# A change to a kernel

A Trainium2 kernel in raw Bass. Each change is traced through the code before it is run; then its result is given, and at the end why.

## The inputs

The reference program's inputs, by name, type and shape:

~~~text
L0_attn_X: float32 [2, 1024, 128]
L0_attn_Wq: float32 [8, 8]
L0_attn_Wk: float32 [8, 8]
L0_attn_Wv: float32 [8, 8]
L0_attn_Wo: float32 [128, 128]
L0_attn_bo: float32 [128]
L0_ffn_w_gate: float32 [128, 8]
L0_ffn_b_gate: float32 [8]
L0_ffn_W1: float32 [8, 128, 512]
L0_ffn_b1: float32 [8, 512]
L0_ffn_W2: float32 [8, 512, 128]
L0_ffn_b2: float32 [8, 128]
L1_attn_W_attn: float32 [128, 384]
L1_attn_b_attn: float32 [384]
L1_attn_W_proj: float32 [128, 128]
L1_attn_b_proj: float32 [128]
L1_attn_bias_table: float32 [32, 16]
L1_ffn_W_gate: float32 [128, 8]
L1_ffn_b_gate: float32 [8]
L1_ffn_W1: float32 [8, 128, 128]
L1_ffn_b1: float32 [8, 128]
L1_ffn_W2: float32 [8, 128, 128]
L1_ffn_b2: float32 [8, 128]
L2_attn_Wq: float32 [128, 128]
L2_attn_bq: float32 [128]
L2_attn_Wk: float32 [128, 128]
L2_attn_bk: float32 [128]
L2_attn_Wv: float32 [128, 128]
L2_attn_bv: float32 [128]
L2_attn_Wo: float32 [128, 128]
L2_attn_bo: float32 [128]
L2_ffn_w_gate: float32 [352, 128]
L2_ffn_w_up: float32 [352, 128]
L2_ffn_w_down: float32 [128, 352]
L3_attn_ln_w: float32 [128]
L3_attn_ln_b: float32 [128]
L3_attn_Wh: float32 [128, 512]
L3_attn_bh: float32 [512]
L3_attn_Wqk: float32 [128, 128]
L3_attn_bqk: float32 [128]
L3_attn_qk_w: float32 [4, 128]
L3_attn_qk_b: float32 [4, 128]
L3_attn_rel_table: float32 [32]
L3_attn_Wout: float32 [256, 128]
L3_attn_bout: float32 [128]
L3_ffn_attn_mask: bool [512, 512]
L3_ffn_Wg: float32 [128, 16]
L3_ffn_Wq: float32 [16, 128, 64]
L3_ffn_bq: float32 [16, 64]
L3_ffn_Wkv: float32 [16, 128, 128]
L3_ffn_bkv: float32 [16, 128]
L3_ffn_Wo: float32 [16, 64, 128]
L3_ffn_bo: float32 [128]
L3_ffn_ln_g: float32 [128]
L3_ffn_ln_b: float32 [128]
~~~

## The kernel

This version passes the check below. Parts that the changes do not touch are left out, as marked.

~~~python
from contextlib import ExitStack
import numpy as np
import concourse.bass as bass
from concourse import mybir
F32 = mybir.dt.float32
BF16 = mybir.dt.bfloat16
I32 = mybir.dt.int32
ALU = mybir.AluOpType
ACT = mybir.ActivationFunctionType
AX = mybir.AxisListType
P = 128
BATCH = 2
SEQ = 1024
TOK = BATCH * SEQ
NT = TOK // P
BT = SEQ // P
HEADS = 16
HD = P // HEADS
PARTS = 3
CHUNKS = 4
CT = NT // CHUNKS
PAIRS = ((0, 0), (0, 1), (0, 2), (1, 0), (1, 1), (2, 0))
NP_ = len(PAIRS)
ROWS = HD * NP_
SROWS = ROWS + 2
VW = 32
QUAD = 4
# ... lines 28 to 31 left out
NEAR = 2 * P
EXPERTS = 8
# ... lines 34 to 36 left out
ERW = 2 * MLP * P + MLP + P
AHEAD = 6
MAGIC = 1.5 * 2.0 ** 23
class Order:
    def __init__(self, nc, ctx, eng, name):
        self.eng, self.sem, self.n, self.base = eng, nc.alloc_semaphore(name), 0, None
# ... lines 43 to 62 left out
def norm_phase(nc, S, name):
    xn = S.xn
    with nc.cleanup_on_exit(), ExitStack() as ctx:
        sb = lambda n, s, d=F32: ctx.enter_context(nc.sbuf_tensor(f"{name}_{n}", s, d))
        sem = lambda n: nc.alloc_semaphore(f"{name}_{n}")
# ... lines 68 to 73 left out
        var_ready, std_ready, xn_ready, turned, copied = (
            sem(n) for n in ("var_ready", "std_ready", "xn_ready", "turned", "copied"))
        block = ctx.enter_context(nc.Block())
        @block.vector
        def _(dve):
# ... lines 79 to 85 left out
            last.then_inc(var_ready, 1)
            dve.wait_ge(std_ready, 1)
            own.step(nc.vector.reciprocal(rstd[:], std[:]))
            for t in range(NT):
                nc.vector.tensor_scalar(xn[:, t, 0:P], S.x[:, t, :], mv[:, t, 0:1], rstd[:, t:t + 1],
                                        ALU.subtract, ALU.mult).then_inc(xn_ready, 1)
        @block.scalar
        def _(act):
            act.wait_ge(var_ready, 1)
            nc.scalar.activation(std[:], mv[:, :, 1], ACT.Sqrt, bias=eps[:]).then_inc(std_ready, 1)
            for g in range(NT // 4):
                act.wait_ge(turned, g + 1)
# ... lines 98 to 101 left out
        def _(pe):
            for g in range(NT // 4):
                pe.wait_ge(xn_ready, 4 * g + 4)
                for t in range(4 * g, 4 * g + 4):
                    last = nc.tensor.transpose(tp[:, g, t % 4, :], xn[:, t, 0:P], S.ident[:])
                last.then_inc(turned, 1)
def front_phase(nc, S, name, layer, xn, loads=None):
    with nc.cleanup_on_exit(), ExitStack() as ctx:
        sb = lambda n, s, d=F32: ctx.enter_context(nc.sbuf_tensor(f"{name}_{n}", s, d))
        sem = lambda n: nc.alloc_semaphore(f"{name}_{n}")
        W = CT * P
        E = EXPERTS
        first = loads is not None
# ... lines 115 to 119 left out
        full = sb("full", [P, 2, W])
        rest = sb("rest", [P, 2, W])
        parts = sb("parts", [P, 2, 2, PARTS, W], BF16)
        v = S.vo[:, 1:, :].rearrange("p q s -> p (q s)").rearrange("p (b h t c) -> p b h t c", b=BATCH, h=HEADS, t=BT)
        tp = ctx.enter_context(nc.psum_tensor(f"{name}_tp", [P, 2, 512], F32))
        ps = ctx.enter_context(nc.psum_tensor(f"{name}_ps", [P, 3, 512], F32))
        pv = ctx.enter_context(nc.psum_tensor(f"{name}_pv", [P, 2, 512], F32))
        gp = ctx.enter_context(nc.psum_tensor(f"{name}_gp", [P, 512], F32))
        x_loaded = [sem(f"x_loaded{c}") for c in range(CHUNKS)]
        stored = [sem(f"stored{i}") for i in range(2)]
        (weights_loaded, gate_loaded, zeroed, ones_set, ones_loaded, eps_set, var_ready, std_ready, xn_ready, turned,
         copied, proj, evac, rest_ready, mid_ready, split, v_proj, v_done, v_filled, gated, shifted, exped, picked,
         totalled, total_kept, ranked, routed) = (sem(n) for n in (
            "weights_loaded", "gate_loaded", "zeroed", "ones_set", "ones_loaded", "eps_set", "var_ready", "std_ready",
            "xn_ready", "turned", "copied", "proj", "evac", "rest_ready", "mid_ready", "split", "v_proj", "v_done",
            "v_filled", "gated", "shifted", "exped", "picked", "totalled", "total_kept", "ranked", "routed"))
        if first:
            ones_row = sb("ones_row", [2, SEQ], BF16)
            logit, expo, tie, pick, within = (sb(n, [P, NT, E]) for n in ("logit", "expo", "tie", "pick", "within"))
            mx = sb("mx", [P, 5, NT])
            total = sb("total", [P, P])
            count, blocks, end, start = (sb(n, [P, E]) for n in ("count", "blocks", "end", "start"))
            past = sb("past", [P, NB, E])
            which = sb("which", [P, NB])
            slot = sb("slot", [P, NT])
            picks = pick[:].rearrange("p t e -> p (t e)")
        scale = 1.0 / np.sqrt(P) if layer == 0 else 1.0 / np.sqrt(HD)
        block = ctx.enter_context(nc.Block())
        @block.tensor
        def _(pe):
            if first:
                pe.wait_ge(weights_loaded, 32)
                pe.wait_ge(gate_loaded, 48)
            for c in range(CHUNKS + 1):
                if c < CHUNKS:
                    pe.wait_ge(xn_ready, CT * (c + 1))
# ... lines 156 to 159 left out
                    last.then_inc(turned, 1)
# ... lines 161 to 164 left out
                for side in range(2):
                    j = 2 * k + side
                    if j >= 3:
                        pe.wait_ge(evac, j - 2)
# ... lines 169 to 183 left out
            if first:
# ... lines 185 to 193 left out
        def _(act):
            if first:
                act.dma_start(S.ident[:], loads["ident"]).then_inc(weights_loaded, 16)
                act.dma_start(S.wt0[:], loads["qkv0"]).then_inc(weights_loaded, 16)
                act.dma_start(S.gate_w[:, 0, :], loads["L0_ffn_w_gate"]).then_inc(gate_loaded, 16)
                act.dma_start(S.gate_b[:, 0, :], rows_bcast(loads["L0_ffn_b_gate"], P)).then_inc(gate_loaded, 16)
                act.dma_start(S.ranks[:], loads["ranks"]).then_inc(gate_loaded, 16)
            def deviation(c):
# ... lines 202 to 212 stand in the diff
                k = c - 1
# ... lines 214 to 225 stand in the diff
                        nc.scalar.activation(full[:, j % 2, :], ps[:, j % 3, :], ACT.Copy, scale=by)
                        nc.scalar.activation(to, ps[:, j % 3, :], ACT.Copy, scale=by).then_inc(evac, 1)
                    else:
# ... lines 229 to 234 stand in the diff
                act.wait_ge(totalled, 1)
                nc.scalar.copy(total[:], tp[:, 0, 0:P]).then_inc(total_kept, 1)
        @block.vector
        def _(dve):
            own = Order(nc, ctx, dve, f"{name}_dve")
# ... lines 240 to 245 stand in the diff
                if first:
                    dve.wait_ge(x_loaded[c], 16)
                for t in range(CT * c, CT * (c + 1)):
                    own.done(nc.vector.bn_stats(stats[:, t, :], S.x[:, t, :]))
                own.settle()
                for t in range(CT * c, CT * (c + 1)):
                    last = nc.vector.bn_aggr(mv[:, t, :], stats[:, t, :])
                last.then_inc(var_ready, 1)
            def normalise(c):
                dve.wait_ge(std_ready, c + 1)
                own.step(nc.vector.reciprocal(rstd[:, CT * c:CT * (c + 1)], std[:, CT * c:CT * (c + 1)]))
# ... lines 257 to 276 stand in the diff
                src = pv[:, k % 2, :].rearrange("p (t h d) -> p h t d", h=HEADS, d=HD)
                if layer == 0:
                    nc.vector.tensor_copy(to, src).then_inc(v_done, 1)
                else:
                    nc.vector.tensor_tensor(to, src, S.bv[:].rearrange("p (h d) -> p h d", h=HEADS).unsqueeze(2)
                                            .to_broadcast([P, HEADS, CT, HD]), ALU.add).then_inc(v_done, 1)
            def route():
                spread = lambda a: a.unsqueeze(2).to_broadcast([P, NT, E])
                over_t = lambda a: a.unsqueeze(1).to_broadcast([P, NT, E])
# ... lines 286 to 289 left out
                dve.wait_ge(gate_loaded, 48)
                dve.wait_ge(gated, CHUNKS)
# ... lines 292 to 294 left out
                nc.vector.tensor_tensor(logit[:], logit[:], spread(mx[:, 0, :]), ALU.subtract).then_inc(shifted, 1)
# ... lines 296 to 308 left out
                own.step(nc.vector.tensor_scalar(blocks[:], count[:], MAGIC, None, ALU.subtract))
# ... lines 310 to 312 left out
                own.step(nc.vector.tensor_tensor(start[:], end[:], blocks[:], ALU.subtract))
# ... lines 314 to 319 left out
                own.step(nc.vector.tensor_tensor(past[:], which_block.unsqueeze(2).to_broadcast([P, NB, E]),
                                                 end[:].unsqueeze(1).to_broadcast([P, NB, E]), ALU.is_ge))
                own.step(nc.vector.tensor_reduce(which[:], past[:], AX.X, ALU.add))
                own.step(nc.vector.tensor_scalar(which[:], which[:], float(E - 1), float(P), ALU.min, ALU.mult))
                own.step(nc.vector.tensor_tensor(which[:], which[:], numbers[:, 0:1].to_broadcast([P, NB]), ALU.add))
# ... lines 325 to 337 stand in the diff
        @block.gpsimd
# ... lines 339 to 358 stand in the diff
                x = loads["L0_attn_X"].rearrange("b (t p) c -> p (b t) c", p=P)
                for c in range(CHUNKS):
                    sp.dma_start(S.x[:, CT * c:CT * (c + 1), :], x[:, CT * c:CT * (c + 1), :]).then_inc(x_loaded[c], 16)
                sp.wait_ge(ones_set, 1)
                sp.wait_ge(zeroed, 1)
                for jj in range(2):
                    for buf in range(2):
                        for pr in range(2):
# ... lines 367 to 378 stand in the diff
    units = [(pr, qt, jj) for pr in range(2) for qt in range(BT) for jj in range(2)]
    uses = units[:2] + ["late"] + units[2:18] + ["turn"] + units[18:]
    USES = len(uses)
    LATE, TURN = uses.index("late"), uses.index("turn")
    LEAD = 9 if causal else 8
    PAIR_END = [uses.index((pr, BT - 1, 1)) + 1 for pr in range(2)]
    groups = [(h, kt) for h in range(2) for kt in range(4 * h + 4 if causal else BT)]
    lows = [max(kt * P - 512 * h, 0) if causal else 0 for h, kt in groups]
    widths = np.array([512 - lo for lo in lows])
    share = [round(float(c)) for c in np.cumsum(widths) * USES / widths.sum()]
    share = [b - a for a, b in zip([0] + share, share)]
# ... lines 390 to 396 stand in the diff
        sem = lambda n: nc.alloc_semaphore(f"{name}_{n}")
        slot_v = sb("slot_v", [P, 2, QUAD, BT, VW])
        if causal:
            bias_a = sb("bias_a", [P, QUAD, NEAR], BF16)
            bias_b = sb("bias_b", [P, 2, QUAD, PARTS, NEAR], BF16)
        probs = sb("probs", [P, 2, QUAD, 512])
# ... lines 403 to 408 left out
        mbank = ctx.enter_context(nc.psum_tensor(f"{name}_mbank", [P, 2, SEQ], F32))
        ebank = ctx.enter_context(nc.psum_tensor(f"{name}_ebank", [P, NE, 512], F32))
        acc = ctx.enter_context(nc.psum_tensor(f"{name}_acc", [P, 512], F32))
        a_loaded = [sem(f"a_loaded{pr}") for pr in range(2)]
        b_loaded = [sem(f"b_loaded{buf}") for buf in range(2)]
        rows_loaded = [sem(f"rows_loaded{pr}") for pr in range(2)]
        zeroed, late_loaded, m_full, m_empty, part_ready, e_full, p_full, p_empty, acc_empty = (
            sem(n) for n in ("zeroed", "late_loaded", "m_full", "m_empty", "part_ready",
                             "e_full", "p_full", "p_empty", "acc_empty"))
        if sort:
            W = P + NEAR
            spare = S.xn[:].rearrange("p t c -> p (t c)")
            table = spare[0:BUCKETS + 1, 0:W]
            rel = spare[0:BUCKETS + 1, W:W + HEADS]
            brow = spare[0:HEADS, 2 * W:3 * W]
            brow2 = spare[0:HEADS, 3 * W:4 * W]
            bparts = sb("bparts", [HEADS, PARTS, W], BF16)
            table_loaded, rel_filled, bias_parts, bias_stored, scaled = (
                sem(n) for n in ("table_loaded", "rel_filled", "bias_parts", "bias_stored", "scaled"))
# ... lines 428 to 450 stand in the diff
                    for j in range(QUAD):
                        sp.dma_start(bias_b[:, buf, j], S.hankel(q * QUAD + j, None)).then_inc(b_loaded[buf], 16)
            def load_rows(pr, buf):
                for jj in range(2):
                    for i in range(2):
                        row = 64 * jj + ROWS + i
                        sp.dma_start(S.b_moving[row:row + 1, buf, pr, :],
                                     mparts[jj * BT:(jj + 1) * BT, pr, i, :]).then_inc(rows_loaded[pr], 16)
            def quad(q, buf, first=False, reuse=True, more=True):
                if not first:
                    sp.wait_ge(m_empty, q * USES + (LATE + 3))
                    load_rows(1, 1 - buf)
                if reuse:
                    sp.wait_ge(p_empty, q * G + (2 - G))
                load_b(q, buf)
                if more:
                    sp.wait_ge(m_full, q * USES + PAIR_END[0])
                    load_a(q + 1, 0)
                sp.wait_ge(m_empty, q * USES + (TURN + 3))
                load_rows(0, buf)
                if more:
                    sp.wait_ge(m_full, q * USES + PAIR_END[1])
# ... lines 473 to 475 left out
            quad(0, 0, first=True, reuse=False)
# ... lines 477 to 482 left out
            sp.wait_ge(m_empty, NQUAD * USES + 3)
            load_rows(1, (NQUAD - 1) % 2)
            if sort:
                sp.dma_start(table, S.buckets).then_inc(table_loaded, 16)
                sp.dma_start(rel[0:BUCKETS, :], S.bias_table).then_inc(table_loaded, 16)
                sp.wait_ge(bias_parts, 5)
                for copy in range(BATCH):
                    sp.dma_start(S.trow.ap()[copy * HEADS:(copy + 1) * HEADS], bparts[:]).then_inc(bias_stored, 16)
# ... lines 491 to 501 stand in the diff
                    nc.gpsimd.indirect_dma_start(
                        out=S.sorted_dram, out_offset=bass.IndirectOffsetOnAxis(ap=S.slot[:, t:t + 1], axis=0),
                        in_=S.xr[:, t, :], in_offset=None).then_inc(rows_sorted, 16)
                pool.wait_ge(rows_sorted, 16 * NT)
                pool.dma_start(S.sorted[:], S.sorted_dram.rearrange("(b p) c -> p b c", p=P)).then_inc(sorted_loaded, 16)
                pool.wait_ge(sorted_loaded, 16)
                pool.wait_ge(expert_loaded, 16 * AHEAD)
            if loads:
                pool.wait_ge(late_loaded, 16 * len(loads))
        @block.tensor
        def _(pe):
            def transpose_maxima(index, bank, pr):
                pe.wait_ge(m_empty, index)
                nc.tensor.transpose(mbank[0:2 * BT, bank, 0:P], negmax[:, pr, :], S.ident[:]).then_inc(m_full, 1)
            def a_use(q, use):
                bank = use % 2
                if uses[use] in ("late", "turn"):
                    transpose_maxima(q * USES + (use + 1), bank, 1 if uses[use] == "late" else 0)
                    return
                pr, qt, jj = uses[use]
                if (qt, jj) == (0, 0):
                    pe.wait_ge(a_loaded[pr], q * A_DMA + A_DMA)
                pe.wait_ge(m_empty, q * USES + (use + 1))
# ... lines 525 to 536 left out
                last.then_inc(m_full, 1)
            def scores(q, g, j, buf):
                h, kt = groups[g]
                s = g * QUAD + j
                pr, jj = j // 2, j % 2
# ... lines 542 to 551 left out
                if near:
                    a, b = (near[0] - kt) * P, (near[-1] + 1 - kt) * P
                    at = near[0] * P - 512 * h
# ... lines 555 to 558 left out
            def values(q, g, buf):
                h, kt = groups[g]
                if kt == 0:
                    pe.wait_ge(acc_empty, q * 2 + (h + 1))
                pe.wait_ge(p_full, q * STEPS + (g * QUAD + QUAD + NE))
                lo = lows[g]
                for j in range(QUAD):
                    last = nc.tensor.matmul(acc[32 * j:32 * (j + 1), lo:512], slot_v[:, buf, j, kt, :],
                                            probs[:, g % 2, j, lo:512], start=kt == 0,
                                            stop=g + 1 == G or groups[g + 1][0] != h)
                last.then_inc(p_empty, 1)
            def turn(q, buf, half, ahead, after):
                pe.wait_ge(b_loaded[buf], half * B_DMA + B_DMA)
# ... lines 572 to 591 left out
                values(q, G - 1, buf)
            pe.sem_inc(p_empty, 2)
            pe.wait_ge(zeroed, 1)
            for use in range(USES):
# ... lines 596 to 602 left out
            transpose_maxima(NQUAD * USES + 2, 0, 1)
            if sort:
                pe.wait_ge(table_loaded, 32)
                pe.wait_ge(rel_filled, 1)
                pe.wait_ge(m_empty, NQUAD * USES + 2)
                nc.tensor.matmul(mbank[0:HEADS, 1, 0:W], rel, table, start=True, stop=True).then_inc(m_full, 1)
# ... lines 609 to 617 stand in the diff
            act.sem_inc(p_full, NE)
            act.sem_inc(acc_empty, 1)
            def copy_out(u, h):
                end = max(g for g in range(G) if groups[g][0] == h)
                act.wait_ge(p_empty, u * G + (end + 3))
                nc.scalar.copy(S.vo[:, bass.ds(u, 1), 512 * h:512 * (h + 1)].rearrange("p o q -> p (o q)"),
                               acc[:]).then_inc(acc_empty, 1)
            with act.Fori(0, NQUAD) as u:
                for g, (h, kt) in enumerate(groups):
                    act.wait_ge(p_empty, u * G + (g + 1))
                    for j in range(QUAD):
                        s = g * QUAD + j
# ... lines 630 to 636 left out
        def _(dve):
            dve.sem_inc(m_empty, 2)
            nc.vector.memset(negmax[:], 0.0).then_inc(zeroed, 1)
            if sort:
                nc.vector.memset(rel[BUCKETS:BUCKETS + 1, :], 1.0).then_inc(rel_filled, 1)
            dve.wait_ge(zeroed, 1)
            def split(index, number, loads, bank, pr):
                dve.wait_ge(m_full, index)
                if loads is not None:
                    dve.wait_ge(rows_loaded[pr], loads)
                src = mbank[0:2 * BT, bank, 0:P]
                nc.vector.tensor_copy(mparts[:, pr, 0, :], src).then_inc(part_ready, 1)
                dve.wait_ge(part_ready, number)
                nc.vector.tensor_tensor(mparts[:, pr, 1, :], src, mparts[:, pr, 0, :],
                                        ALU.subtract).then_inc(m_empty, 1)
            def quad(q, loaded, earlier):
                for use, what in enumerate(uses):
                    index = q * USES + (use + 1)
# ... lines 655 to 658 left out
                    else:
                        pr, qt, jj = what
                        dve.wait_ge(m_full, index)
                        at = jj * BT + qt
# ... lines 663 to 670 left out
            if sort:
                dve.wait_ge(m_full, NQUAD * USES + 2)
                nc.vector.tensor_copy(brow, mbank[0:HEADS, 1, 0:W]).then_inc(bias_parts, 1)
# ... lines 674 to 676 left out
                nc.vector.tensor_tensor(brow2, brow, bparts[:, 0, :], ALU.subtract).then_inc(bias_parts, 1)
# ... lines 678 to 682 left out
                dve.wait_ge(late_loaded, 16 * len(loads))
# ... lines 684 to 693 left out
            if weights is not None:
                own = Order(nc, ctx, dve, f"{name}_dve")
                for i in range(2):
                    part = weights[:, i * blocks * FP4:(i + 1) * blocks * FP4]
                    own.step(fp4_steps(nc, own, part, part, blocks, fp4_tmp))
def project_phase(nc, S, name, w, bias, linear=None):
    BQ = HEADS // QUAD
    with nc.cleanup_on_exit(), ExitStack() as ctx:
        sb = lambda n, s, d=F32: ctx.enter_context(nc.sbuf_tensor(f"{name}_{n}", s, d))
        sem = lambda n: nc.alloc_semaphore(f"{name}_{n}")
# ... lines 704 to 710 left out
        pr = ctx.enter_context(nc.psum_tensor(f"{name}_pr", [P, 2, 512], F32))
# ... lines 712 to 772 left out
        def _(act):
            for t in range(NT):
# ... lines 775 to 777 left out
                nc.scalar.copy(yT[:, t % 2, :], tp[:, t % 2, 0:P]).then_inc(copied, 1)
# ... lines 779 to 783 left out
def sparse_moe_phase(nc, S, name):
    with nc.cleanup_on_exit(), ExitStack() as ctx:
        sb = lambda n, s, d=F32: ctx.enter_context(nc.sbuf_tensor(f"{name}_{n}", s, d))
        sem = lambda n: nc.alloc_semaphore(f"{name}_{n}")
# ... lines 788 to 796 left out
        turned, x_ready, h_full, h_done, y_full, raw_ready, y_ready, tokens_ready, added = (
            sem(n) for n in ("turned", "x_ready", "h_full", "h_done", "y_full", "raw_ready", "y_ready",
# ... lines 799 to 808 left out
        def _(pe):
            def turn(b):
                if b >= 2:
                    pe.wait_ge(x_ready, b - 1)
                nc.tensor.transpose(tp[:, b % 2, 0:P], S.sorted[:, b, 0:P], S.ident[:]).then_inc(turned, 1)
# ... lines 814 to 851 left out
        def _(dve):
            nc.vector.tensor_copy(token[:], S.sorted[:, :, P + 1]).then_inc(tokens_ready, 1)
            def take(b):
                dve.wait_ge(turned, b + 1)
# ... lines 856 to 872 left out
            for i in range(4):
                dve.wait_ge(returned[i], 16)
                part = slice(i * NT // 4, (i + 1) * NT // 4)
                nc.vector.tensor_tensor(S.x[:, part, :], S.x[:, part, :], back[:, part, :], ALU.add).then_inc(added, 1)
# ... lines 877 to 888 left out
        def _(sp):
            for i in range(3):
                sp.wait_ge(sent[i], 16 * ((NB - 1 - i) // 3 + 1))
            for i in range(4):
                part = slice(i * NT // 4, (i + 1) * NT // 4)
# ... lines 894 to 898 left out
def moe_phase(nc, S, name, top, w_gate, gate_bias, w1, b1, w2, b2):
    MC = w2.shape[2]
    CH = 512
    HB = 4
    E = EXPERTS
    with nc.cleanup_on_exit(), ExitStack() as ctx:
        sb = lambda n, s, d=F32: ctx.enter_context(nc.sbuf_tensor(f"{name}_{n}", s, d))
        sem = lambda n: nc.alloc_semaphore(f"{name}_{n}")
# ... lines 907 to 919 left out
        gated, shifted, exped, w_ready, w_turned, wT_ready, w_stored, wE_loaded, h_full, h_done, y_full, y_empty, summed, summed_start, turned, added = (
# ... lines 921 to 925 left out
        def _(pe):
# ... lines 927 to 931 left out
            def hidden(c, e):
                for m in range(MC):
                    k = e * MC + m
                    pe.wait_ge(h_done, c * (E * MC) + (k + 1))
                    nc.tensor.matmul(hp[:, k % HB, :], w1[:, e, m * P:(m + 1) * P],
                                     S.xnT[:, bass.ds(c * CH, CH)], start=True, stop=True).then_inc(h_full, 1)
# ... lines 938 to 960 left out
            for t in range(NT):
# ... lines 962 to 964 left out
                nc.tensor.matmul(hp[:, t % HB, 0:P], total[:, t * P:(t + 1) * P], S.ident[:],
                                 start=False, stop=True).then_inc(turned, 1)
# ... lines 967 to 997 left out
        def _(dve):
# ... lines 999 to 1023 left out
            with dve.Fori(0, TOK // CH) as c:
                for e in range(E):
# ... lines 1026 to 1032 left out
                    part = total[:, bass.ds(c * CH, CH)]
                    nc.vector.tensor_tensor(part, part, prod[:, e % 2, :], ALU.add).then_inc(summed, 1)
            for t in range(NT):
                dve.wait_ge(turned, t + 1)
                nc.vector.tensor_tensor(S.x[:, t, :], hp[:, t % HB, 0:P], S.x[:, t, :], ALU.add).then_inc(added, 1)
def linear_phase(nc, S, name, qT, state):
    with nc.cleanup_on_exit(), ExitStack() as ctx:
        sb = lambda n, s, d=F32: ctx.enter_context(nc.sbuf_tensor(f"{name}_{n}", s, d))
        sem = lambda n: nc.alloc_semaphore(f"{name}_{n}")
# ... lines 1042 to 1047 left out
        pv = ctx.enter_context(nc.psum_tensor(f"{name}_pv", [P, 2, 512], F32))
# ... lines 1049 to 1052 left out
        G = NT // 4
# ... lines 1054 to 1092 left out
        def _(dve):
# ... lines 1094 to 1110 left out
            def back(i):
                dve.wait_ge(exp_ready, i + 1)
                g = i % G
                dst = (qT[:, g * 512:(g + 1) * 512] if i < G
# ... lines 1115 to 1137 left out
def fp4_steps(nc, own, src, out, blocks, tmp):
# ... lines 1139 to 1144 left out
    own.step(V.tensor_reduce(big, wide(src), AX.X, ALU.max, apply_absolute_value=True))
# ... lines 1146 to 1152 left out
    rounded = V.tensor_tensor(u, u, magic, ALU.subtract)
# ... lines 1154 to 1157 left out
def fp4_phase(nc, S, name):
# ... lines 1159 to 1161 left out
    G = 2
    NG = NT // G
    with nc.cleanup_on_exit(), ExitStack() as ctx:
        sb = lambda n, s, d=F32: ctx.enter_context(nc.sbuf_tensor(f"{name}_{n}", s, d))
        sem = lambda n: nc.alloc_semaphore(f"{name}_{n}")
# ... lines 1167 to 1181 left out
        x_ready, turned, copied, gu, siluted, h_ready, rounded, hq_ready, h_turned, h_copied, down, added = (
            sem(n) for n in ("x_ready", "turned", "copied", "gate_up", "silu", "h_ready",
# ... lines 1184 to 1186 left out
        def _(pe):
            for i in range(2):
# ... lines 1189 to 1191 left out
                last.then_inc(turned, 1)
# ... lines 1193 to 1195 left out
            last.then_inc(turned, 1)
            for i in range(NT // 4):
# ... lines 1198 to 1202 left out
                last.then_inc(turned, 1)
# ... lines 1204 to 1232 left out
        def _(act):
            for i in range(2):
                act.wait_ge(turned, i + 1)
                nc.scalar.copy(wgu[:, i, :], tp[:, i, 0:3 * P]).then_inc(copied, 1)
            act.wait_ge(turned, 3)
# ... lines 1238 to 1240 left out
            for i in range(NT // 4):
                act.wait_ge(turned, 4 + i)
                nc.scalar.copy(xqT[:, i * 512:(i + 1) * 512], tp[:, (i + 1) % 2, :]).then_inc(copied, 1)
# ... lines 1244 to 1295 left out
def renorm_phase(nc, S, name):
    with nc.cleanup_on_exit(), ExitStack() as ctx:
        sb = lambda n, s, d=F32: ctx.enter_context(nc.sbuf_tensor(f"{name}_{n}", s, d))
        sem = lambda n: nc.alloc_semaphore(f"{name}_{n}")
# ... lines 1300 to 1308 left out
        var_ready, std_ready, z_ready, zw_ready, side, turned, copied = (
            sem(n) for n in ("var_ready", "std_ready", "z_ready", "zw_ready", "side", "turned", "copied"))
# ... lines 1311 to 1313 left out
        def _(dve):
# ... lines 1315 to 1321 left out
            last.then_inc(var_ready, 1)
            dve.wait_ge(std_ready, 1)
            own.step(nc.vector.reciprocal(rstd[:], std[:]))
            for t in range(NT):
                nc.vector.tensor_scalar(z[:, t, :], S.xn[:, t, :], mv[:, t, 0:1], rstd[:, t:t + 1],
                                        ALU.subtract, ALU.mult).then_inc(z_ready, 1)
# ... lines 1328 to 1332 left out
            for g in range(NT // 4):
                s = slice(4 * g, 4 * g + 4)
                dve.wait_ge(side, 3 * g + 3)
# ... lines 1336 to 1338 left out
        def _(pool):
            for g in range(NT // 4):
                s = slice(4 * g, 4 * g + 4)
                pool.wait_ge(z_ready, 4 * g + 4)
                for i, op in ((2, ALU.mult), (3, ALU.add), (4, ALU.add)):
                    src = z[:, s] if i == 2 else zg[:, s]
                    nc.gpsimd.tensor_tensor(zg[:, s], src, row(i), op).then_inc(side, 1)
                    pool.wait_ge(side, 3 * g + i - 1)
        @block.scalar
        def _(act):
            act.wait_ge(var_ready, 1)
            nc.scalar.activation(std[:], mv[:, :, 1], ACT.Sqrt, bias=eps[:]).then_inc(std_ready, 1)
            for g in range(NT // 4):
                act.wait_ge(turned, g + 1)
# ... lines 1353 to 1356 left out
        def _(pe):
            for g in range(NT // 4):
# ... lines 1359 to 1361 left out
                last.then_inc(turned, 1)
def gau_phase(nc, S, name):
    with nc.cleanup_on_exit(), ExitStack() as ctx:
        sb = lambda n, s, d=F32: ctx.enter_context(nc.sbuf_tensor(f"{name}_{n}", s, d))
        sem = lambda n: nc.alloc_semaphore(f"{name}_{n}")
# ... lines 1367 to 1393 left out
        G = NT // 4
# ... lines 1395 to 1397 left out
        def _(sp):
# ... lines 1399 to 1401 left out
            sp.dma_start(b_rev[:], bass.AP(S.row3_dram.tensor, 0, [[1, P], [1, P]])).then_inc(rev_loaded, 16)
# ... lines 1403 to 1481 left out
        def _(act):
# ... lines 1483 to 1495 left out
            for t in range(NT + 1):
                if t < NT and t % BT < BT - 1:
# ... lines 1498 to 1501 left out
                    nc.scalar.copy(state[:, n % 2, :], pst[:, 0:HIDDEN]).then_inc(st_ready, 1)
                if t:
# ... lines 1504 to 1506 left out
                    nc.scalar.copy(gT[:, (t - 1) % 2, :], pg[:, (t - 1) % 2, 0:HIDDEN]).then_inc(gT_ready, 1)
# ... lines 1508 to 1591 left out
def expert_rows(w1, b1, w2, b2):
    w1, b1, w2, b2 = (np.asarray(a) for a in (w1, b1, w2, b2))
    rows = np.zeros((EXPERTS, P, ERW), np.float32)
# ... lines 1595 to 1601 left out
def late_loads(S, I):
    loads = [
# ... lines 1604 to 1645 left out
def network(nc, I, out, layers=(0, 1, 2, 3)):
    with ExitStack() as ctx:
        sb = lambda n, s, d=F32: ctx.enter_context(nc.sbuf_tensor(n, s, d))
        S = Store()
        S.x = sb("x", [P, NT, P])
        S.xn = sb("xn", [P, NT, P])
        S.xnT = sb("xnT", [P, TOK])
        S.ident = sb("ident", [P, P])
        S.anti32 = sb("anti32", [P, P])
        S.anti = sb("anti", [P, P], BF16)
        S.b_row = sb("b_row", [P, 6, P])
        S.b2col = sb("b2col", [P, 1])
        S.same_head = sb("same_head", [P, P])
        S.head_of = sb("head_of", [P, HEADS])
        S.wfp = sb("wfp", [P, 6 * P + 352])
        S.bqk_raw = sb("bqk_raw", [P, 2])
        S.bqk = sb("bqk", [P, 2])
        S.wt0 = sb("wt0", [P, 3, P])
        S.wot = sb("wot", [P, 5, P])
        S.gate_w = sb("gate_w", [P, 2, EXPERTS])
        S.gate_b = sb("gate_b", [P, 2, EXPERTS])
        S.falling = sb("falling", [P, EXPERTS])
        S.b1 = sb("b1", [P, EXPERTS])
        S.ranks = sb("ranks", [P, 3 * P + 2 * EXPERTS + NT + NB])
        S.slot = sb("slot", [P, NT], I32)
        S.expert_at = sb("expert_at", [P, NB], I32)
        S.b2_1 = sb("b2_1", [EXPERTS, P])
        S.w_dram = nc.dram_tensor("w_rows", (EXPERTS, TOK), F32).ap()
        S.quad_mask = sb("quad_mask", [P, 2, P])
        S.lin_mask = sb("lin_mask", [P, P])
        S.table3 = sb("table3", [BUCKETS, 2 * P])
        S.rel3 = sb("rel3", [BUCKETS, 1])
        S.wh3 = sb("wh3", [P, 4 * P])
        S.wqk3 = sb("wqk3", [P, P])
        S.wo3 = sb("wo3", [P, 2, P])
        S.bh3 = sb("bh3", [P, 4 * P])
        S.col3 = sb("col3", [P, 1])
        S.row3 = sb("row3", [P, 5, P])
        S.aff3_raw = sb("aff3_raw", [P, 8])
# ... lines 1685 to 1701 stand in the diff
            if part is None:
                return bass.AP(S.trow, at, [[1, P], [W, PARTS], [1, NEAR]])
            return bass.AP(S.trow, at, [[1, P], [1, NEAR]])
        S.hankel = hankel
        first_half = ctx.enter_context(ExitStack())
        early = lambda n, s, d=F32: first_half.enter_context(nc.sbuf_tensor(n, s, d))
        S.vo = early("vo", [P, NQUAD + 1, SEQ])
        S.a_still = early("a_still", [P, 2, 2, SEQ], BF16)
        S.a_moving = early("a_moving", [P, 2, SEQ], BF16)
        S.b_still = early("b_still", [P, 2, 2, 2, SEQ], BF16)
        S.b_moving = early("b_moving", [P, 2, 2, SEQ], BF16)
        S.wa1 = early("wa1", [P, 3 * P])
        S.wp1 = early("wp1", [P, P])
        S.sorted_dram = nc.dram_tensor("sorted_rows", (NB * P, ROW), F32).ap()
        S.spread_dram = nc.dram_tensor("spread_rows", (TOK + NB * P, P), F32).ap()
        S.expert_rows = I["expert_rows"]
        S.empty_rows = I["empty_rows"]
        S.w1_1 = early("w1_1", [P, EXPERTS, P])
        S.w2_1 = early("w2_1", [P, EXPERTS, 1, P])
        layer0 = ctx.enter_context(ExitStack())
        mine = lambda n, s, d=F32: layer0.enter_context(nc.sbuf_tensor(n, s, d))
        S.xr = mine("xr", [P, NT, ROW])
        S.expert = mine("expert", [P, AHEAD, ERW])
        S.sorted = mine("sorted", [P, NB, ROW])
        S.wqk = [[S.wt0[:, 0, :], S.wt0[:, 1, :]], [S.wa1[:, 0:P], S.wa1[:, P:2 * P]]]
        S.wv = [S.wt0[:, 2, :], S.wa1[:, 2 * P:3 * P]]
        S.buckets, S.bias_table = I["buckets"], I["L1_attn_bias_table"]
# ... lines 1729 to 1741 left out
        if 2 in layers:
            norm_phase(nc, S, "n2")
            with nc.sbuf_tensor("q2T", [P, TOK], F32) as qT, nc.sbuf_tensor("state", [P, BATCH, P + HEADS], F32) as st:
# ... lines 1745 to 1757 left out
def kernel(**inputs):
# ... lines 1759 to 1773 left out
    turned = lambda n: np.asarray(given.pop(n)).T
# ... lines 1775 to 1793 left out
~~~

## The check

Each version is built for the chip and then run in the instruction-level simulator with its race detector on. The run must end, and the outputs must be finite and agree with the reference within bounds. A version can fail by a data race, a semaphore race, a deadlock, NaN or inf, wrong values, a read of memory that it has not written, or a refusal by the build. The simulator fills memory that was never written with NaN and refuses most reads of bytes that still belong to an earlier tile. The race detector takes semaphore waits and drains, with what follows from them, as order. Queue order serves between TensorE's matmuls and transposes, except in the row-tile case below; on another engine it does not order a compute instruction's write after an earlier compute instruction's read, whatever the distance. It also counts as data races, when nothing orders them, two engines on one PSUM bank and 32-partition quadrant, reads included; two matmuls from different row tiles of one tiling mode into one bank and quadrant; and two Pool instructions in which different Q7 cores both read or both write the same 16 partitions, the cores being counted from each operand's start partition. A wait on an engine's compute instruction covers its earlier compute instructions. Most reads of SBUF or PSUM bytes last written under another tensor's name are refused, padding included.

## Change 1, to the kernel above

~~~diff
--- before.py
+++ after.py
@@ -202,11 +202,13 @@
                 act.wait_ge(var_ready, c + 1)
                 nc.scalar.activation(std[:, CT * c:CT * (c + 1)], mv[:, CT * c:CT * (c + 1), 1], ACT.Sqrt, bias=eps[:]
                                      ).then_inc(std_ready, 1)
+            def middle(j):
+                act.wait_ge(rest_ready, j + 1)
+                nc.scalar.copy(parts[:, j // 2 % 2, j % 2, 1, :], rest[:, j % 2, :]).then_inc(mid_ready, 1)
             act.wait_ge(eps_set, 1)
-            deviation(0)
+            for c in range(CHUNKS):
+                deviation(c)
             for c in range(CHUNKS + 1):
-                if c + 1 < CHUNKS:
-                    deviation(c + 1)
                 if c < CHUNKS:
                     act.wait_ge(turned, c + 1)
                     nc.scalar.copy(S.xnT[:, c * W:(c + 1) * W], tp[:, c % 2, :]).then_inc(copied, 1)
@@ -214,12 +216,14 @@
                 if k < 0:
                     continue
                 if k >= 2:
-                    act.wait_ge(stored[k % 2], 32 * (k // 2))
+                    act.wait_ge(stored[k % 2], 96 * (k // 2))
                 for side in range(2):
                     j = 2 * k + side
                     act.wait_ge(proj, j + 1)
                     if j >= 2:
                         act.wait_ge(rest_ready, j - 1)
+                    if j >= 1:
+                        middle(j - 1)
                     to = parts[:, k % 2, side, 0, :]
                     by = scale if side == 0 else 1.0
                     if layer == 0:
@@ -229,6 +233,7 @@
                         bias = S.bqk[:, side:side + 1]
                         nc.scalar.activation(full[:, j % 2, :], ps[:, j % 3, :], ACT.Identity, bias=bias, scale=by)
                         nc.scalar.activation(to, ps[:, j % 3, :], ACT.Identity, bias=bias, scale=by).then_inc(evac, 1)
+            middle(2 * CHUNKS - 1)
             if first:
                 act.wait_ge(shifted, 1)
                 nc.scalar.activation(expo[:], logit[:], ACT.Exp).then_inc(exped, 1)
@@ -240,6 +245,7 @@
             nc.vector.memset(eps[:], LN_EPS).then_inc(eps_set, 1)
             if first:
                 nc.vector.memset(S.b_still[:], 0.0).then_inc(zeroed, 1)
+                nc.vector.memset(S.a_moving[:], 0.0).then_inc(zeroed, 1)
                 for i in range(2):
                     own.done(nc.vector.memset(S.wfp[352 - 2 * P:P, (3 * i + 2) * P:(3 * i + 3) * P], 0.0))
             def measure(c):
@@ -257,20 +263,17 @@
                 for t in range(CT * c, CT * (c + 1)):
                     nc.vector.tensor_scalar(xn[:, t, 0:P], S.x[:, t, :], mv[:, t, 0:1], rstd[:, t:t + 1],
                                             ALU.subtract, ALU.mult).then_inc(xn_ready, 1)
-            def divide(k):
-                for side in range(2):
-                    j = 2 * k + side
-                    dve.wait_ge(evac, j + 1)
-                    if j >= 2:
-                        dve.wait_ge(split, j - 1)
-                    nc.vector.tensor_tensor(rest[:, j % 2, :], full[:, j % 2, :],
-                                            parts[:, k % 2, side, 0, :], ALU.subtract
-                                            ).then_inc(rest_ready, 1)
-                    dve.wait_ge(rest_ready, j + 1)
-                    nc.vector.tensor_copy(parts[:, k % 2, side, 1, :], rest[:, j % 2, :]
-                                          ).then_inc(mid_ready, 1)
+            def divide(j):
+                dve.wait_ge(evac, j + 1)
+                nc.vector.tensor_tensor(rest[:, j % 2, :], full[:, j % 2, :], parts[:, j // 2 % 2, j % 2, 0, :],
+                                        ALU.subtract).then_inc(rest_ready, 1)
+            def finish(j):
+                dve.wait_ge(mid_ready, j + 1)
+                nc.vector.tensor_tensor(parts[:, j // 2 % 2, j % 2, 2, :], rest[:, j % 2, :],
+                                        parts[:, j // 2 % 2, j % 2, 1, :], ALU.subtract).then_inc(split, 1)
+            def values(k):
                 if k == 0:
-                    dve.wait_ge(v_filled, 2)
+                    dve.wait_ge(v_filled, 2 if first else 1)
                 dve.wait_ge(v_proj, k + 1)
                 t = CT * k % BT
                 to = v[:, CT * k // BT, :, t:t + CT, 0:HD]
@@ -325,13 +328,16 @@
                 nc.vector.tensor_copy(S.expert_at[:], which[:]).then_inc(routed, 1)
                 dve.wait_ge(routed, 4)
             measure(0)
-            for c in range(CHUNKS + 1):
+            for c in range(CHUNKS):
                 if c + 1 < CHUNKS:
                     measure(c + 1)
-                if c < CHUNKS:
-                    normalise(c)
-                if c >= 1:
-                    divide(c - 1)
+                normalise(c)
+            for k in range(CHUNKS):
+                divide(2 * k)
+                values(k)
+                finish(2 * k)
+                divide(2 * k + 1)
+                finish(2 * k + 1)
             if first:
                 route()
             dve.wait_ge(v_done, CHUNKS)
@@ -339,20 +345,12 @@
         def _(pool):
             if first:
                 nc.gpsimd.memset(ones_row[:], 1.0).then_inc(ones_set, 1)
-            nc.gpsimd.memset(S.vo[:, 1:, :], 0.0).then_inc(v_filled, 1)
-            pool.wait_ge(v_filled, 1)
+                for t in (S.a_still, S.b_moving):
+                    nc.gpsimd.memset(t[:], 0.0).then_inc(zeroed, 1)
+                nc.gpsimd.memset(S.vo[:, 1:, :], 0.0).then_inc(v_filled, 1)
+                pool.wait_ge(zeroed, 4)
+                pool.wait_ge(v_filled, 1)
             nc.gpsimd.memset(v[:, :, :, :, HD:HD + 1], 1.0).then_inc(v_filled, 1)
-            for k in range(CHUNKS):
-                for side in range(2):
-                    j = 2 * k + side
-                    pool.wait_ge(mid_ready, j + 1)
-                    nc.gpsimd.tensor_tensor(parts[:, k % 2, side, 2, :], rest[:, j % 2, :],
-                                            parts[:, k % 2, side, 1, :], ALU.subtract
-                                            ).then_inc(split, 1)
-            if first:
-                for t in (S.a_still, S.a_moving, S.b_moving):
-                    nc.gpsimd.memset(t[:], 0.0).then_inc(zeroed, 1)
-                pool.wait_ge(zeroed, 4)
         @block.sync
         def _(sp):
             if first:
@@ -367,12 +365,16 @@
                             sp.dma_start(S.b_still[64 * jj + ROWS:64 * jj + SROWS, buf, pr, jj, :],
                                          ones_row[:]).then_inc(ones_loaded, 16)
             for k in range(CHUNKS):
-                sp.wait_ge(split, 2 * k + 2)
+                to = S.stack[k // 2, :, :, :, k % 2 * W:(k % 2 + 1) * W]
                 for side in range(2):
-                    sp.dma_start(S.stack[side, :, k // 2 * P:(k // 2 + 1) * P, k % 2 * W:(k % 2 + 1) * W]
-                                 .rearrange("n p t -> p n t"), parts[:, k % 2, side]).then_inc(stored[k % 2], 16)
+                    sp.wait_ge(split, 2 * k + side + 1)
+                    for at, n in ((0, 3), (3, 2), (5, 1)):
+                        part = 0 if side else (0, 3, 5).index(at)
+                        src = parts[:, k % 2, side, part:part + (n if side else 1), :]
+                        sp.dma_start(to[:, at:at + n, side, :], src.to_broadcast([P, n, W])
+                                     ).then_inc(stored[k % 2], 16)
             for i in range(2):
-                sp.wait_ge(stored[i], 32 * (CHUNKS // 2))
+                sp.wait_ge(stored[i], 96 * (CHUNKS // 2))
             if first:
                 sp.wait_ge(ones_loaded, 16 * 8)
 def attention_phase(nc, S, name, causal, loads=(), weights=None, sort=False):
@@ -390,7 +392,7 @@
     G = len(groups)
     STEPS = QUAD * G
     NE = 3
-    A_DMA, B_DMA = (224, 464) if causal else (192, 400)
+    A_DMA, B_DMA = (96, 144) if causal else (64, 80)
     assert USES % 2 == 0 and G % 2 == 0 and sum(share) == USES
     with nc.cleanup_on_exit(), ExitStack() as ctx:
         sb = lambda n, s, d=F32: ctx.enter_context(nc.sbuf_tensor(f"{name}_{n}", s, d))
@@ -428,23 +430,25 @@
             rows_cleared, expert_loaded, rows_sorted, sorted_loaded = (
                 sem(n) for n in ("rows_cleared", "expert_loaded", "rows_sorted", "sorted_loaded"))
         block = ctx.enter_context(nc.Block())
+        a_src = S.stack_heads.rearrange("(q pr jj) r (s t) -> pr jj s q r t", pr=2, jj=2, s=2)
+        b_src = S.stack_heads.rearrange("(q pr jj) r (s t) -> jj s q r pr t", pr=2, jj=2, s=2)
         @block.sync
         def _(sp):
             def load_a(q, pr, only=(0, 1)):
                 for jj in only:
-                    head = q * QUAD + (2 * pr + jj)
-                    for side, dst in enumerate((S.a_still[:, pr, jj, :], S.a_moving[:, pr, :])):
-                        for at, rows, src in S.head_parts(head, side):
-                            sp.dma_start(dst[64 * jj + at:64 * jj + at + rows], src).then_inc(a_loaded[pr], 16)
+                    for s, dst in enumerate((S.a_still[64 * jj:64 * jj + ROWS, pr, jj, :],
+                                             S.a_moving[64 * jj:64 * jj + ROWS, pr, :])):
+                        sp.dma_start(dst, a_src[pr, jj, s][bass.ds(q, 1)].rearrange("o r t -> (o r) t")
+                                     ).then_inc(a_loaded[pr], 16)
                     if causal:
                         sp.dma_start(bias_a[:, 2 * pr + jj, :], S.hankel(q * QUAD + (2 * pr + jj), 0)
                                      ).then_inc(a_loaded[pr], 16)
             def load_b(q, buf):
-                for j in range(QUAD):
-                    pr, jj = j // 2, j % 2
-                    for side, dst in enumerate((S.b_moving[:, buf, pr, :], S.b_still[:, buf, pr, jj, :])):
-                        for at, rows, src in S.head_parts(q * QUAD + j, side):
-                            sp.dma_start(dst[64 * jj + at:64 * jj + at + rows], src).then_inc(b_loaded[buf], 16)
+                for jj in range(2):
+                    for s, dst in enumerate((S.b_moving[64 * jj:64 * jj + ROWS, buf],
+                                             S.b_still[64 * jj:64 * jj + ROWS, buf, :, jj, :])):
+                        sp.dma_start(dst, b_src[jj, s][bass.ds(q, 1)].rearrange("o r pr t -> (o r) pr t")
+                                     ).then_inc(b_loaded[buf], 16)
                 sp.dma_start(slot_v[:, buf].rearrange("p j t c -> p (j t c)"),
                              S.vo[:, bass.ds(q + 1, 1), :].rearrange("p o c -> p (o c)")).then_inc(b_loaded[buf], 16)
                 if causal:
@@ -491,11 +495,15 @@
                 sp.wait_ge(bias_stored, 16 * BATCH)
         @block.gpsimd
         def _(pool):
+            if loads:
+                pool.wait_ge(m_full, USES)
             for dst, src in loads:
                 pool.dma_start(dst, src).then_inc(late_loaded, 16)
             if sort:
+                pool.wait_ge(m_full, 2 * USES)
                 pool.dma_start(S.sorted_dram, S.empty_rows).then_inc(rows_cleared, 16)
                 for b in range(AHEAD):
+                    pool.wait_ge(m_full, (2 * b + 6) * USES // 2)
                     fetch_expert(nc, S, b).then_inc(expert_loaded, 16)
                 pool.wait_ge(rows_cleared, 16)
                 for t in range(NT):
@@ -609,9 +617,8 @@
             turn(NQUAD - 1, 1, NQUAD // 2 - 1, False, False)
         @block.scalar
         def _(act):
-            for side, dst in enumerate((S.a_still[:, 0, 1, :], S.a_moving[:, 0, :])):
-                for at, rows, src in S.head_parts(1, side):
-                    act.dma_start(dst[64 + at:64 + at + rows], src).then_inc(a_loaded[0], 16)
+            for s, dst in enumerate((S.a_still[64:64 + ROWS, 0, 1, :], S.a_moving[64:64 + ROWS, 0, :])):
+                act.dma_start(dst, a_src[0, 1, s, 0]).then_inc(a_loaded[0], 16)
             if causal:
                 act.dma_start(bias_a[:, 1, :], S.hankel(1, 0)).then_inc(a_loaded[0], 16)
             nc.scalar.preload_act_table(ACT.Exp)
@@ -1685,17 +1692,10 @@
         S.aff3 = sb("aff3", [P, 8])
         S.row3_dram = nc.dram_tensor("row3_dram", (1, 2 * P), F32).ap()
         S.bv = S.b_row[:, 2, :]
-        stack = nc.dram_tensor("stack", (2, PARTS, BATCH * P, SEQ), BF16)
+        stack = nc.dram_tensor("stack", (BATCH, P, NP_, 2, SEQ), BF16)
         S.trow = nc.dram_tensor("trow", (BATCH * HEADS, PARTS, P + NEAR), BF16)
         S.stack = stack.ap()
-        heads = S.stack.rearrange("s n (h d) t -> h s n d t", d=HD)
-        PART = BATCH * P * SEQ
-        def head_parts(head, side):
-            at = heads[bass.ds(head, 1), side].offset
-            return [(n0 * HD, n * HD, bass.AP(stack, at + (0 if side else i * PART),
-                                              [[PART if side else 0, n], [SEQ, HD], [1, SEQ]]))
-                    for i, (n0, n) in enumerate(((0, 3), (3, 2), (5, 1)))]
-        S.head_parts = head_parts
+        S.stack_heads = S.stack.rearrange("b (h d) n s t -> (b h) (d n) (s t)", h=HEADS)
         def hankel(n, part):
             at = S.trow.ap()[bass.ds(n, 1)].offset
             W = P + NEAR
~~~

### Trace

1. The diff, in order.
 - ACT, front phase: new `middle(j)` copies `rest` to part 1 of `parts` and increments `mid_ready`. All four `deviation(c)` move ahead of the loop. The `stored` wait goes from 32 to 96 per round. `middle(j - 1)` comes before the evacuation of j, and `middle(7)` follows the loop.
 - DVE: new memset of `S.a_moving`, incrementing `zeroed`. `divide` is split into `divide`, `finish` and `values`. The `v_filled` wait becomes 2 or 1. All `normalise` calls come before all `divide` calls.
 - Pool: the part-2 subtraction is removed. The `S.a_still` and `S.b_moving` memsets move to the front and increment `zeroed`. The `S.vo` memset runs only when `first`.
 - SP, front phase: three stores per side into the new `S.stack` layout.
 - Attention: `a_src`, `b_src`, `load_a`, `load_b`, ACT's first load, `A_DMA`, `B_DMA`, and Pool waits on `m_full`.
 - Network: `stack` becomes (2, 128, 6, 2, 1024), and `stack_heads` replaces `head_parts`.

2. ACT deviations. DVE runs measure(0), measure(1), normalise(0), measure(2), normalise(1), and so on. normalise(c) needs `std_ready` c+1, which needs only `var_ready` c+1. ACT's four deviations need `var_ready` 1 to 4, and measure(3) precedes normalise(2). No cycle is formed.

3. The `rest` ring. divide(2) writes `rest[:, 0]`, read by ACT's middle(0) and DVE's finish(0). Is the write ordered after both? divide(2) waits `evac` 3. ACT gives that after middle(1), which waited `rest_ready` 2, the increment of divide(1). divide(1) follows finish(0) on DVE, and a wait on an engine's compute instruction covers its earlier compute instructions, so finish(0) is covered; middle(0) is earlier on ACT. For divide(7), `evac` 8 follows middle(6), which waited on divide(6), behind finish(5). The removed `split` wait is replaced by this chain.

4. The `full` and `parts` rings. The ACT write of `full[:, j % 2]` waits `rest_ready` j-1, which is divide(j-2), its reader. At k=2, `stored[0]` must reach 96: two sides, three stores, 16 each. The k=2 stores come only after `split` 5, so no later increment fills that count. middle(j) runs after the `stored` wait of its own k, and finish(j) waits `mid_ready` j+1, so parts 1 and 2 are guarded too. The final wait is 192 per semaphore, which matches two rounds.

5. Progress of the pipeline. finish(0) needs `mid_ready` 1, which ACT issues once `proj` 2 and `rest_ready` 1 are met. divide(0) needs `evac` 1, already given. PE at j=3 waits `evac` 1. values(0) needs `v_proj` 1 and `v_filled`. The lines around `v_proj` on PE are left out. finish(7) needs middle(7), placed after the loop. Nothing printed closes a cycle.

6. Stores. Side 0 broadcasts part 0 to pairs 0–2, part 1 to 3–4, part 2 to 5. Side 1 takes parts 0–2, then 0–1, then 0. That matches `PAIRS`. The destination slice `to[:, at:at + n, side, :]` is [128, n, 512], disjoint for each k, side and group. The Trainium skill's DMA page lets a source repeat a name, as in a broadcast; the destinations do not repeat.

7. `S.vo` in layer 1. The memset is now skipped, so columns 9–31 of each 32-wide slot hold layer 0 attention output, finite, under the same name. Columns 0–7 are rewritten by `values` and column 8 by Pool's memset, with `v_filled` 1 awaited. The padding columns produce only rows 32j+9 to 32j+31 of `acc`. How the project phase uses those rows is in left-out lines, so no finding rests on this.

8. Pool's `zeroed` wait of 4. Increments are DVE `S.b_still`, DVE `S.a_moving`, Pool `S.a_still`, Pool `S.b_moving`: four. That wait needs all of them and is sound.

9. SP's wait on the same semaphore. Unchanged lines read `sp.wait_ge(ones_set, 1)` then `sp.wait_ge(zeroed, 1)`, followed by DMAs of `ones_row` into rows 48–49 and 112–113 of `S.b_still`. Which increment does the value 1 name? In the old code Pool's `zeroed` memsets followed `pool.wait_ge(mid_ready, j + 1)` for every j. Those DVE instructions come after the `S.b_still` memset, so the first increment was always DVE's. The removed loop took those waits with it.
 Now Pool issues `memset(ones_row[:], 1.0)` and then `memset` of `S.a_still` with `.then_inc(zeroed, 1)`, with no wait before either. DVE issues the `eps` memset and then `memset(S.b_still[:], 0.0).then_inc(zeroed, 1)`. Nothing orders the two engines.

10. Which comes first? `S.b_still` has 2·2·2·1024 = 8192 elements per partition, and the Trainium skill's VectorE page gives a memset one cycle per element, about 8.5 µs at 0.96 GHz. `S.a_still` has 4096 elements on Pool, behind 1024 of `ones_row`; GpSimd is described as about line rate for one input. Pool may well increment first. Either order is allowed in any case, so `zeroed` 1 can be met by Pool's `S.a_still` or by DVE's `S.b_still`.

11. Consequence. If Pool's increment satisfies SP, the ones rows are stored to `S.b_still` while DVE's zeros are still being written: the same bytes with no order. The wait is ambiguous before that DMA is issued. `ones_set` comes from Pool and says nothing about DVE. The x loads ahead of it on SP wait for nothing of DVE's, and the printed lines show no other wait of SP on it.

12. Attention layout. In `stack_heads`, b has a stride of 16 heads, so (b h) merges to 32. (d n) steps 2048 and merges to 48 rows, and (s t) is 2048. Row order becomes d·6+n on both still and moving sides, so the contraction pairs as before. With q of 8, pr 2, jj 2, head = 4q+2pr+jj agrees with the old code.

13. Counts. `load_a` for one pr: 2 jj × 2 sides × 16 = 64, plus 32 when causal, 96. `load_b`: 4 × 16 + 16 = 80, plus 64, 144. ACT's first load supplies jj=1 for pr 0. These agree with the constants.

14. Pool in attention. The largest added wait is at b=5: 16·USES//2 = 8·USES, and `m_full` reaches 8·USES in the last quad, with no PE wait on Pool's loads there in the printed lines. This ends.

15. Weighing. The rings, stores, head layout and counts hold on the printed lines. The fault is in layer 0's front phase: `sp.wait_ge(zeroed, 1)` can now be met by Pool's `S.a_still` memset as well as by DVE's `S.b_still` memset. The ambiguous wait comes ahead of the unordered write of `S.b_still`, which is the second way of reporting the same fault. The forecast is a semaphore race, with a data race on `S.b_still` next in likelihood.

Verdict before the run: it fails with a semaphore race (chance of passing: 5 in 100).

### Result

The version failed with a semaphore race.

~~~text
SemaphoreRace: SP (I-410) waits for semaphore $108 s0_zeroed >= 1, which can be met by Pool (I-396) (incremented it to 1) and also by DVE (I-212) (incremented it to 3), DVE (I-213) (incremented it to 4): on hardware the wait may pass after either.
~~~

## Trying a fix

Step 9 found this: SP (I-410) waits `zeroed` >= 1; Pool (I-396), the `S.a_still` memset, made it 1, while DVE (I-212), `S.b_still`, and DVE (I-213), `S.a_moving`, made it 3 and 4. SP must wait for all four increments, as Pool already does.

~~~diff
--- before.py
+++ after.py
@@ -359,5 +359,5 @@
                     sp.dma_start(S.x[:, CT * c:CT * (c + 1), :], x[:, CT * c:CT * (c + 1), :]).then_inc(x_loaded[c], 16)
                 sp.wait_ge(ones_set, 1)
-                sp.wait_ge(zeroed, 1)
+                sp.wait_ge(zeroed, 4)
                 for jj in range(2):
                     for buf in range(2):
~~~

Exactly four memsets increment `zeroed` when `first`, so a count of 4 leaves no choice and covers DVE's `S.b_still` zeros before the ones rows land. None of the four waits on SP, so no cycle forms, and the x loads are issued earlier. What remains is a fault that this one hid, in the new stores, in the attention loads or in the padding of `S.vo`; the printed lines show none. Chance of passing: 88 in 100.

The patched version passed the check.

The pass confirms that `sp.wait_ge(zeroed, 4)` removes the ambiguous wait and that no further fault shows in the check; the patched version was not run on a chip. It cures the fault but adds more order than needed: the `ones_row` DMAs, and SP's stores queued behind them, now also wait for `S.a_still`, `S.b_moving` and `S.a_moving`, where only `S.b_still` matters. The printed lines show no other place to mend.

## Why change 1 failed

The rule is the check's: a wait for at least a count is unsafe when an increment that it did not count can meet it in place of one that it counted, and is ordered neither after the wait nor after the increments that it counted. Before the change, Pool's memsets on `zeroed` stood behind `pool.wait_ge(mid_ready, j + 1)`, fed by DVE copies later than the `S.b_still` memset, so DVE always gave the first increment.

A chip can be harmed. The Trainium skill's architecture overview says engines run in parallel and order themselves only by semaphores. SP could issue the `ones_row` DMAs into `S.b_still` before or during DVE's zeroing, and zeros that land after the ones rows would erase them (not run).

The trace in hindsight. The forecast was right. Steps 9 and 10 decided it, and both hold: the first finds the lost `mid_ready` waits, the second that either order is open. The recounted values stand: four increments on `zeroed`, 96 per `stored` round, 64 or 96 for `A_DMA`, 80 or 144 for `B_DMA`, 8·USES for b=5. Step 7 is too broad: it gives the padding columns of `S.vo` layer 0 attention output without exception, but `copy_out` writes plane `u` and the printed loop ends at `NQUAD - 1`, so on the printed lines the last plane keeps the zeros of layer 0's memset, and `back` in `sparse_moe_phase` takes planes 0 and 1. The forecast did not rest on it. The second form in step 11, the unordered write of `S.b_still`, is gone in the patched version, because a count of 4 includes that memset. The pass also settles, for the check only, the padding doubt of step 7 and the PE order in step 5, which rested on left-out lines.

To carry over. When work that increments a shared semaphore is moved ahead of the waits it stood behind, list every increment of that semaphore and test whether each lower-valued wait can now be met by another engine's increment than the one it was written for.
